# A change to a kernel

A Trainium2 kernel in raw Bass. Each change is traced through the code before it is run; then its result is given, and at the end why.

## The inputs

From the reference program:

~~~python
kernel_name = 'mk_adj_ffn_d4_adj_256_16a8cf'
~~~

The reference program's inputs, by name, type and shape:

~~~text
x: float32 [2708, 256]
adj: float32 [2708, 2708]
L0_gnn_W: float32 [256, 512]
L0_ffn_router_w: float32 [32, 256]
L0_ffn_router_b: float32 [32]
L0_ffn_W1: float32 [32, 256, 64]
L0_ffn_b1: float32 [32, 64]
L0_ffn_W2: float32 [32, 64, 256]
L0_ffn_b2: float32 [32, 256]
L1_gnn_W1: float32 [256, 256]
L1_gnn_b1: float32 [256]
L1_gnn_W2: float32 [256, 256]
L1_gnn_b2: float32 [256]
L1_gnn_W3: float32 [256, 256]
L1_gnn_b3: float32 [256]
L1_gnn_g1: float32 [256]
L1_gnn_be1: float32 [256]
L1_gnn_g2: float32 [256]
L1_gnn_be2: float32 [256]
L1_gnn_g3: float32 [256]
L1_gnn_be3: float32 [256]
L1_ffn_gate_w: float32 [256, 8]
L1_ffn_gate_b: float32 [8]
L1_ffn_W1: float32 [8, 256, 512]
L1_ffn_b1: float32 [8, 512]
L1_ffn_W2: float32 [8, 512, 256]
L1_ffn_b2: float32 [8, 256]
L2_gnn_W_proj: float32 [256, 256]
L2_gnn_b_proj: float32 [256]
L2_gnn_W_gcn: float32 [256, 256]
L2_gnn_b_gcn: float32 [256]
L2_ffn_Wg: float32 [256, 8]
L2_ffn_bg: float32 [8]
L2_ffn_bias: float32 [8]
L2_ffn_W1: float32 [8, 256, 512]
L2_ffn_b1: float32 [8, 512]
L2_ffn_W2: float32 [8, 512, 256]
L2_ffn_b2: float32 [8, 256]
L3_gnn_Wm: float32 [256, 256]
L3_gnn_al: float32 [64]
L3_gnn_ar: float32 [64]
L3_ffn_sW1: float32 [256, 256]
L3_ffn_sb1: float32 [256]
L3_ffn_sW2: float32 [256, 128]
L3_ffn_sb2: float32 [128]
L3_ffn_sW3: float32 [128, 256]
L3_ffn_sb3: float32 [256]
L3_ffn_eW1: float32 [4, 256, 128]
L3_ffn_eb1: float32 [4, 128]
L3_ffn_eW2: float32 [4, 128, 64]
L3_ffn_eb2: float32 [4, 64]
L3_ffn_eW3: float32 [4, 64, 256]
L3_ffn_eb3: float32 [4, 256]
L3_ffn_gW: float32 [256, 4]
L3_ffn_gb: float32 [4]
~~~

## The kernel

This version passes the check below. Parts that the changes do not touch are left out, as marked.

~~~python
from contextlib import ExitStack
import numpy as np
import concourse.bass as bass
from concourse import mybir
F32 = mybir.dt.float32
F16 = mybir.dt.float16
ALU = mybir.AluOpType
ACT = mybir.ActivationFunctionType
AX = mybir.AxisListType
N = 2708
D = 256
P = 128
KT = -(-N // P)
NP = KT * P
FT = D // P
CH = 6
CW = 452
# ... lines 18 to 21 left out
PR = KT // 2
LN_EPS = 1e-5
HEADS, HF = 4, 64
# ... lines 25 to 57 left out
def build(nc, io):
    ctx = ExitStack()
    with ctx:
# ... lines 61 to 66 left out
        XX = sb("XX", [P, KT * D])
        R2 = sb("R2", [P, KT * (HS + D) // 2])
        BIG = sb("BIG", [P, 7 * SLOT + 2048])
# ... lines 70 to 79 left out
        def pslot(u):
            return BIG[:, u * SLOT:(u + 1) * SLOT].bitcast(F16).rearrange("p (h k c) -> p h k c", h=2, k=KT)
        def aslot(u):
            return BIG[:, u * SLOT:(u + 1) * SLOT].rearrange("p (k c) -> p k c", k=KT)
# ... lines 84 to 121 left out
        which = sb("which", [P, 2 * KT], F16)
# ... lines 123 to 198 left out
            def wait(self, eng, n, count):
                if count > 0:
                    eng.wait_ge(self[n], self.base[n] + count)
# ... lines 202 to 242 left out
        def const_dve(v):
# ... lines 244 to 253 left out
            v.tensor_tensor(rowl[:, :], rowsf[:, :], rowh[:, :], ALU.subtract).then_inc(LC["v"], 1)
            v.tensor_tensor(b2l[:, :, :].rearrange("p a b -> p (a b)"), b2f[:, :],
                            b2h[:, :, :].rearrange("p a b -> p (a b)"), ALU.subtract).then_inc(LC["v"], 1)
# ... lines 257 to 262 left out
        class Weights:
# ... lines 264 to 276 left out
            def act(self, act, first=0, last=None):
                for b in range(first, self.n if last is None else last):
                    m = self.base + b
                    act.wait_ge(WS[f"ld{m % 4}"], 16 * (m // 4) + 16)
                    act.activation(self.hi[:, self.at(b)], wstage[:, m % 4, 0:self.width], ACT.Copy).then_inc(WS["hi"], 1)
            def pool(self, pool):
                for b in range(self.n):
                    m = self.base + b
                    pool.wait_ge(WS["hi"], m + 1)
                    pool.tensor_tensor(self.lo[:, self.at(b)], wstage[:, m % 4, 0:self.width], self.hi[:, self.at(b)],
                                       ALU.subtract).then_inc(WS["lo"], 1)
# ... lines 288 to 297 left out
            def act(self, act, first=0, last=None):
                pass
            def pool(self, pool):
                pass
        class LaterWeights:
# ... lines 303 to 322 left out
            def high(self, act, s, g):
                for b in (2 * g, 2 * g + 1):
                    m = self.base + b
                    act.wait_ge(WS[f"ld{m % 4}"], 16 * (m // 4) + 16)
                    s.wait(act, f"w{b % 4}", 16 * (b // 4))
                    act.activation(self.cut[:, b % 4, 0, :], self.raw[:, b % 4, :], ACT.Copy).then_inc(WS["hi"], 1)
            def low(self, pool):
                for b in range(self.N):
                    m = self.base + b
                    pool.wait_ge(WS["hi"], m + 1)
                    pool.tensor_tensor(self.cut[:, b % 4, 1, :], self.raw[:, b % 4, :], self.cut[:, b % 4, 0, :], ALU.subtract)\
                        .then_inc(WS["lo"], 1)
# ... lines 335 to 346 left out
        def root_act(act, q, n, s):
            k = ac.inc(act.activation(nrt[:, 5, q:q + n], mvt[:, q:q + n, 1], ACT.Ln, bias=eps[:, 0:1]))
            act.wait_ge(ac.sem, k)
            act.activation(nrt[:, 0, q:q + n], nrt[:, 5, q:q + n], ACT.Exp, scale=-0.5).then_inc(s["le"], 1)
        def root_pool(pool, q, n, s):
            k = po.inc(pool.tensor_scalar(nrt[:, 5, q:q + n], mvt[:, q:q + n, 1], LN_EPS, None, ALU.add))
            pool.wait_ge(po.sem, k)
            pool.tensor_tensor(nrt[:, 0, q:q + n], nrt[:, 5, q:q + n], mhalf[:, 0:n], ALU.pow).then_inc(s["le"], 1)
        def newton(v, q, n, last=True):
            r = nrt[:, 0, q:q + n]
            k = dv.inc(v.scalar_tensor_tensor(nrt[:, 1, q:q + n], mvt[:, q:q + n, 1], LN_EPS, r, ALU.add, ALU.mult))
            v.wait_ge(dv.sem, k)
            k = dv.inc(v.scalar_tensor_tensor(nrt[:, 2, q:q + n], nrt[:, 1, q:q + n], -0.5, r, ALU.mult, ALU.mult))
            v.wait_ge(dv.sem, k)
            op = v.scalar_tensor_tensor(nrt[:, 3, q:q + n], nrt[:, 2, q:q + n], 1.5, r, ALU.add, ALU.mult)
            if not last:
                return op
            v.wait_ge(dv.sem, dv.inc(op))
            return v.scalar_tensor_tensor(nrt[:, 4, q:q + n], mvt[:, q:q + n, 0], -1.0, nrt[:, 3, q:q + n],
                                          ALU.mult, ALU.mult)
# ... lines 367 to 375 left out
        def low_half(v, s, j, b):
            s.wait(v, "xh", j + 1)
            v.tensor_tensor(xtp[:, j % 2, 1, :, :], ps[:, b, :].rearrange("p (q c) -> p q c", q=4), xtp[:, j % 2, 0, :, :],
                            ALU.subtract).then_inc(s["xl"], 1)
# ... lines 380 to 383 left out
        def scales(v, s, j):
            s.wait(v, "le", j + 1)
            newton(v, 2 * (j % 3), 2).then_inc(s["rs"], 1)
        def normals(act, s, j):
            s.wait(act, "rs", j + 1)
# ... lines 389 to 400 left out
        def high_half(act, s, j, b):
            s.wait(act, "t", j + 1)
            s.wait(act, "mm", j - 1)
            act.activation(xtp[:, j % 2, 0, :, :], ps[:, b, :].rearrange("p (q c) -> p q c", q=4), ACT.Copy)\
               .then_inc(s["xh"], 1)
        class S0:
            def __init__(self):
                self.st = Stage("seq", tx=PR, xe=PR, ag=PR, le=PR, rs=PR, y=PR, t=PR, xh=PR, xl=PR, mm=PR, xa=PR,
                                hh=PR, hl=PR)
                self.done = [self.st.end("hl")]
            def pe(self, pe):
# ... lines 412 to 438 left out
                for i in range(PR + 3):
                    if i + 1 < PR:
                        turn_in(i + 1)
                    if 0 <= i - 3 < PR:
# ... lines 443 to 449 stand in the diff
                def rows_in(i):
                    s.wait(act, "tx", i + 1)
                    act.activation(x[:, pair(i), :], bank2(2 + i % 2), ACT.Copy).then_inc(s["xe"], 1)
                rows_in(0)
                for i in range(PR + 4):
# ... lines 455 to 457 left out
                    if 0 <= j < PR:
                        s.wait(act, "mm", j + 1)
                        b = 4 + 2 * (j % 2)
                        act.activation(HAh[:, pair(j), 0:D], ps[:, b:b + 2, D:2 * D], ACT.Copy).then_inc(s["hh"], 1)
# ... lines 462 to 465 left out
                        root_act(act, 2 * (i % 3), 2, s)
                    if i == 1:
                        W[0].act(act)
# ... lines 469 to 477 stand in the diff
                    k = None
                    j = i - 5
                    if 0 <= j < PR:
# ... lines 481 to 483 left out
                        v.tensor_tensor(HAl[:, pair(j), :], ps[:, b:b + 2, D:2 * D], HAh[:, pair(j), 0:D], ALU.subtract)\
# ... lines 485 to 489 left out
                    if 0 <= i - 3 < PR:
                        low_half(v, s, i - 3, (i - 3) % 2)
                    if i < PR:
# ... lines 493 to 498 stand in the diff
                self.st = Stage("seq", g0=n + 16, g1=n + 16, g2=n, g3=n, ta=PR, ag=PR, le=PR, rs=PR, y=PR, t=PR, xh=PR, xl=PR,
                                mm=PR, nn=PR, hh=PR, hl=PR)
                self.experts, self.route = experts, route
# ... lines 502 to 530 left out
            def act(self, act):
                s = self.st
                for i in range(PR + 4):
                    j = i - 4
                    if 0 <= j < PR:
                        s.wait(act, "mm", j + 1)
                        act.activation(nrow[:, pair(j), :], bank2(4 + j % 2), ACT.Copy).then_inc(s["nn"], 1)
# ... lines 538 to 601 left out
        class C1:
            GR = -(-PR // 2)
            xg4 = XX[:, 0:2048].bitcast(F16).rearrange("p (u h f t c) -> p u h f t c", u=2, h=2, f=FT, t=4)
            th = XX[:, 2048:3072].rearrange("p (m n) -> p m n", m=FT)
            h2 = XX[:, 3072:5120].bitcast(F16).rearrange("p (u h m t c) -> p u h m t c", u=2, h=2, m=FT, t=4)
            def __init__(self, experts, before):
                n = 16 * (KT // 4)
                self.st = Stage("seq", d0=n + 16, d1=n + 16, d2=n, d3=n, ta=PR, ag=PR, le=PR, rs=PR, y=PR, t=PR, xh=PR, xl=PR,
                                fm=self.GR, th=self.GR, h2h=self.GR, h2l=self.GR, mm=PR, hh=PR, hl=PR)
# ... lines 611 to 623 left out
            def pe(self, pe):
                s = self.st
                after(pe, self.experts, W[2], *self.before)
                def project(g):
                    n = self.tiles(g)
                    s.wait(pe, "xl", min(2 * g + 2, PR))
                    s.wait(pe, "th", g)
# ... lines 631 to 649 left out
                for i in range(PR + 8):
                    j = i - 3
                    if 0 <= j < PR and (j % 2 == 1 or j == PR - 1):
                        project(j // 2)
                    if 0 <= i - 7 < PR:
# ... lines 655 to 661 stand in the diff
                for i in range(PR + 9):
                    j = i - 8
                    if 0 <= j < PR:
                        s.wait(act, "mm", j + 1)
                        act.activation(HAh[:, pair(j), 0:D], bank2(6 + j % 2), ACT.Copy).then_inc(s["hh"], 1)
                    j = i - 2
                    if 0 <= j < PR:
# ... lines 669 to 672 left out
                        act.activation(out, ps[:, 2 + j % 2, :].rearrange("p (a f c) -> p a f c", a=2, f=FT), ACT.Copy)\
                           .then_inc(s["xh"], 1)
                    j = i - 4
                    if 0 <= j < PR and (j % 2 == 1 or j == PR - 1):
# ... lines 677 to 680 left out
                        for m in range(FT):
                            op = act.activation(self.th[:, m, 0:n * P], ps[:, 4 + m, 0:n * P], ACT.Tanh,
                                                bias=cols[:, b0 + m:b0 + m + 1])
                        op.then_inc(s["th"], 1)
                        s.wait(act, "th", g + 1)
                        s.wait(act, "mm", 2 * g - 2)
                        act.activation(self.h2[:, g % 2, 0, :, 0:n, :], self.th[:, :, 0:n * P].rearrange("p m (t c) -> p m t c", c=P),
# ... lines 688 to 694 stand in the diff
                    j = i - 9
                    if 0 <= j < PR:
                        s.wait(v, "hh", j + 1)
                        v.tensor_tensor(HAl[:, pair(j), :], bank2(6 + j % 2), HAh[:, pair(j), 0:D], ALU.subtract)\
# ... lines 699 to 702 left out
                    if 0 <= j < PR:
                        g = j // 2
                        s.wait(v, "xh", j + 1)
                        ts = slice(2 * (j % 2), 2 * (j % 2) + 2)
                        hi, lo = (self.xg4[:, g % 2, h, :, ts, :].rearrange("p f a c -> p a f c") for h in range(2))
                        v.tensor_tensor(lo, ps[:, 2 + j % 2, :].rearrange("p (a f c) -> p a f c", a=2, f=FT), hi, ALU.subtract)\
# ... lines 709 to 717 left out
                    j = i - 5
                    if 0 <= j < PR and (j % 2 == 1 or j == PR - 1):
                        g = j // 2
                        n = self.tiles(g)
# ... lines 722 to 727 stand in the diff
                n = 16 * (KT // 4)
                self.st = Stage("seq", d0=n + 16, d1=n + 16, d2=n, d3=n, ta=PR, ag=PR, le=PR, rs=PR, y=PR, t=PR, xh=PR, xl=PR,
                                tx=PR, xe=PR, pz=2, mm=PR, hh=PR, fm=len(self.SPREAD), nn=len(self.SPREAD))
                self.experts = experts
                self.done = [self.st.end(n) for n in ("xl", "xe", "pz", "mm", "hh", "nn")]
# ... lines 733 to 735 left out
            def pe(self, pe):
# ... lines 737 to 764 left out
                def spread(i):
                    c, h = self.SPREAD[i]
                    s.wait(pe, "nn", i)
                    cs = slice(c * CW, (c + 1) * CW)
# ... lines 769 to 786 left out
            def act(self, act):
                s = self.st
                after(act, self.experts)
                for i in range(PR + 4):
                    j = i - 4
                    if 0 <= j < PR:
                        s.wait(act, "mm", j + 1)
                        act.activation(x[:, pair(j), :], bank2(4 + j % 2), ACT.Copy).then_inc(s["hh"], 1)
                    k = {6: (0,), 7: (1, 2), 8: (3,), 9: (4, 5), 10: (6,), 11: (7,)}.get(i, ())
                    for z in k:
                        c, h = self.SPREAD[z]
                        s.wait(act, "fm", z + 1)
                        act.activation(GAT.first(h)[:, c * CW:(c + 1) * CW], ps[:, 7, 0:CW], ACT.Copy, scale=-0.8)\
                           .then_inc(s["nn"], 1)
                    j = i - 2
                    if 0 <= j < PR:
                        s.wait(act, "tx", j + 1)
                        act.activation(self.columns(xT, j), self.tile(j % 2), ACT.Copy).then_inc(s["xe"], 1)
                        s.wait(act, "t", j + 1)
                        act.activation(self.columns(XH, j), self.tile(2 + j % 2), ACT.Copy).then_inc(s["xh"], 1)
# ... lines 807 to 836 left out
        class Rows:
# ... lines 838 to 842 left out
            def turn(self, pe, s, t, done):
                s.wait(pe, "rl", t + 1)
                s.wait(pe, "xv", t - 1)
                for q in range(4):
                    mm = pe.transpose(ps[:, 2 + t % 2, 0:D].bitcast(F16)[:, q * P:(q + 1) * P],
                                      row[:, t % 3, q * P:(q + 1) * P], ident16[:, :])
                mm.then_inc(s["t"], 1)
            def logits(self, pe, s, t):
                E = self.E
                s.wait(pe, "xv", t + 1)
                out = ps[:, 6 + t // PR, t % PR * E:(t % PR + 1) * E]
                for f in range(FT):
                    w = self.w + f * E
                    mm3(pe, out, xt[:, t % 4, f, :], xt[:, t % 4, 2 + f, :], WH[:, w:w + E], WLo[:, w:w + E], start=f == 0)
                for i, r in enumerate(self.rows):
                    a, n = _ROWS[r]
                    pe.matmul(out, ones16[:, 0:P], rowh[:, a:a + n], start=False, stop=False)
                    mm = pe.matmul(out, ones16[:, 0:P], rowl[:, a:a + n], start=False, stop=i == len(self.rows) - 1)
                mm.then_inc(s["lg"], 1)
            def high(self, act, s, t, turned):
                s.wait(act, "rs", t + 1)
                act.activation(yln[:, t % 4, :], x[:, t, :], ACT.Identity, bias=nrt[:, 4, t % 4:t % 4 + 1],
                               scale=nrt[:, 3, t % 4:t % 4 + 1]).then_inc(s["y"], 1)
                if t >= 3:
                    s.wait(act, f"sr{t % 3}", 16 * (t // 3))
                    s.wait(act, "t", turned + t - 2)
                s.wait(act, "y", t + 1)
                act.activation(row[:, t % 3, 0:D], yln[:, t % 4, :], ACT.Copy).then_inc(s["rh"], 1)
            def low(self, v, s, t):
                s.wait(v, "rh", t + 1)
                v.tensor_tensor(row[:, t % 3, D:2 * D], yln[:, t % 4, :], row[:, t % 3, 0:D], ALU.subtract).then_inc(s["rl"], 1)
            def away(self, act, s, t, turned):
                s.wait(act, "t", turned + t + 1)
                s.wait(act, "lg", t - 3)
                act.activation(xt[:, t % 4, :, :].rearrange("p q c -> p (q c)"), ps[:, 2 + t % 2, 0:D].bitcast(F16), ACT.Copy)\
                   .then_inc(s["xv"], 1)
                act.dma_start(xrows[t * P:(t + 1) * P, :], row[:, t % 3, :]).then_inc(s[f"sr{t % 3}"], 16)
# ... lines 880 to 883 left out
        def zero_tail(pool, s):
            t = KT - 1
            s.wait(pool, "lo", t - 2)
            pool.memset(aslot(4 + t % 3)[:, :, NC - t * P:P], 0.0).then_inc(s["zp"], 1)
        class P0:
            def __init__(self, flow):
                self.rows = Rows(E0, 4 * D, ["router_b"])
                self.st = Stage("seq", **{f"d{4 + u}": 16 * len(range(u, KT, 3)) for u in range(3)},
                                **{f"w{u}": 16 * len(range(u, KT, 4)) for u in range(4)},
                                hi=KT, lo=KT, used=KT, ev=KT, ag=KT, le=KT, t=KT, zp=1, **Rows.totals())
                self.flow = flow
                self.done = [self.st.end(n) for n in ("sr0", "sr1", "sr2", "w0", "w1", "w2", "w3", "lg")]
                self.freed = [self.st.end(n) for n in ("used", "w0", "w1", "w2", "w3")]
            def pool(self, pool):
                zero_tail(pool, self.st)
            def load(self, sp, t):
                s = self.st
                dst = aslot(4 + t % 3)
# ... lines 902 to 904 left out
            def sp(self, sp):
                s = self.st
                for t in range(KT):
                    s.wait(sp, "lo", t + 1)
                    sp.dma_start(scratch[t], pslot(t % 4)).then_inc(s[f"w{t % 4}"], 16)
                    if t + 3 < KT:
                        self.load(sp, t + 3)
            def pe(self, pe):
                s, rows = self.st, self.rows
                for t in range(KT):
                    s.wait(pe, "lo", t + 1)
                    s.wait(pe, "ev", t - 1)
                    pr = pslot(t % 4)
                    out = ps[:, t % 2, :]
                    for k in range(KT):
                        if t == 0 and k % 2 == 0:
                            self.flow.st.wait(pe, "hl", k // 2 + 1)
                        if t >= 2 and k == 4:
                            rows.turn(pe, s, t - 2, 0)
                        if t >= 2 and k == 13:
                            rows.logits(pe, s, t - 2)
                        mm = three(pe, out, pr, k, HAh, HAl, D + 1, k == 0, k == KT - 1)
                    mm.then_inc(s["used"], 1)
# ... lines 928 to 933 stand in the diff
                    s.wait(act, f"d{4 + t % 3}", 16 * (t // 3) + 16)
                    if t == KT - 1:
                        s.wait(act, "zp", 1)
                    if t >= 4:
# ... lines 938 to 945 stand in the diff
                    if 0 <= t - 1 < KT:
# ... lines 947 to 953 stand in the diff
                def split(t):
                    s.wait(v, "hi", t + 1)
                    v.tensor_tensor(pslot(t % 4)[:, 1], aslot(4 + t % 3), pslot(t % 4)[:, 0], ALU.subtract).then_inc(s["lo"], 1)
                def take(t):
                    acc = ps[:, t % 2, :]
                    s.wait(v, "used", t + 1)
# ... lines 960 to 962 left out
                    k = dv.inc(v.reciprocal(rdt[:, 1, t % 4:t % 4 + 1], rdt[:, 0, t % 4:t % 4 + 1]))
                    v.wait_ge(dv.sem, k)
                    v.scalar_tensor_tensor(x[:, t, :], acc[:, 0:D], rdt[:, 1, t % 4:t % 4 + 1], x[:, t, :], ALU.mult, ALU.add)\
# ... lines 966 to 973 stand in the diff
                        statistics(v, s, t - 1, (t - 1) % 4)
# ... lines 975 to 981 stand in the diff
        class P1:
            def __init__(self, flow, free, kept):
                self.rows = Rows(E1, 6 * D, ["gate_b"])
                T3 = 3 * KT
                self.st = Stage("seq", **{f"d{u}": 16 * T3 // 6 for u in range(6)}, d6=16 * KT, cb=KT,
                                used=T3, e1=T3, ev=T3, ag=T3 + KT, le=T3 + KT, ny=2 * KT, xh=2 * KT, xl=2 * KT, mm=2 * KT,
# ... lines 988 to 991 left out
                self.freed = [self.st.end("used"), self.st.end("rl"), self.st.end("cb")]
                self.counted = [self.st.end("cb")]
            def sp(self, sp):
                s = self.st
                after(sp, self.free, self.kept)
                for n in range(3 * KT):
                    s.wait(sp, "used", n - 5)
                    sp.dma_start(pslot(n % 6), scratch[n % KT]).then_inc(s[f"d{n % 6}"], 16)
# ... lines 1000 to 1008 left out
            def pe(self, pe):
                s, rows, T3 = self.st, self.rows, 3 * KT
# ... lines 1011 to 1020 left out
                def turn(m):
                    s.wait(pe, "ny", m + 1)
                    s.wait(pe, "xl", m - 1)
                    for f in range(FT):
                        mm = pe.transpose(ps[:, 2 + m % 2, f * P:(f + 1) * P], nrow[:, m % KT, f * P:(f + 1) * P], ident[:, :])
                    mm.then_inc(s["t"], 1)
# ... lines 1027 to 1036 left out
                for n in range(T3):
# ... lines 1038 to 1060 left out
                    mm.then_inc(s["used"], 1)
# ... lines 1062 to 1064 left out
            def act(self, act):
                s, rows = self.st, self.rows
                def raw(m):
                    s.wait(act, "used", m + 1)
# ... lines 1069 to 1080 left out
                for i in range(3):
                    s.wait(act, "gm", i + 1)
                    act.activation(gbe[:, i, :, :].rearrange("p w n -> p (w n)"), ps[:, 5 + i, :], ACT.Copy).then_inc(s["gb"], 1)
                s.wait(act, "gm", 4)
                act.activation(bgh[:, :], ps[0:1, 4, 0:D], ACT.Copy).then_inc(s["gb"], 1)
# ... lines 1086 to 1110 left out
            def dve(self, v):
                s, rows = self.st, self.rows
# ... lines 1113 to 1126 left out
                def right(m):
                    t, (h, l) = m % KT, self.H[m // KT + 1]
                    s.wait(v, "hh", m + 1)
                    v.scalar_tensor_tensor(l[:, t, :], ps[:, 4 + m % 2, 0:D], dinv[:, t:t + 1], h[:, t, 0:D], ALU.mult, ALU.subtract)\
                     .then_inc(s["hl"], 1)
                def norm(m, q):
                    t, i = m % KT, m // KT
                    k = dv.inc(v.scalar_tensor_tensor(yln[:, t % 4, :], nrow[:, t, :], mvt[:, q, 0:1], gbe[:, i, 0, :],
                                                      ALU.subtract, ALU.mult))
# ... lines 1136 to 1142 left out
                for m in range(3 * KT):
# ... lines 1144 to 1151 left out
                    s.wait(v, "le", m + 1 if m < 2 * KT else 2 * KT + 2 * t + 1)
                    v.wait_ge(dv.sem, dv.inc(newton(v, q, 1, last=False)))
                    op = norm(m, q)
                    if m < 2 * KT:
# ... lines 1156 to 1159 left out
                        v.tensor_tensor(xt[:, m % 4, 2:4, :], ps[:, 2 + m % 2, 0:D].rearrange("p (f c) -> p f c", f=FT),
                                        xt[:, m % 4, 0:2, :], ALU.subtract).then_inc(s["xl"], 1)
# ... lines 1162 to 1168 left out
                        count(m // 3)
                    s.wait(v, "le", 2 * KT + 2 * t + 2)
                    newton(v, t % 4, 1).then_inc(s["rs"], 1)
                    rows.low(v, s, t)
# ... lines 1173 to 1179 stand in the diff
                self.freed = [self.st.end("used")]
            def sp(self, sp):
                s = self.st
                after(sp, self.free, self.top)
                def loads(src):
                    src = src.rearrange("(k p) i -> p k i", p=P)
                    for t in range(KT):
                        s.wait(sp, "lo", t - 2)
                        cols = min(P, NC - t * P)
                        sp.dma_start(aslot(4 + t % 3)[:, :, 0:cols], src[:, :, t * P:t * P + cols]).then_inc(s[f"d{4 + t % 3}"], 16)
# ... lines 1190 to 1193 left out
            def pe(self, pe):
                s, rows = self.st, self.rows
                for t in range(KT):
                    s.wait(pe, "lo", t + 1)
                    s.wait(pe, "ev", t - 1)
                    pr = pslot(t % 4)
                    out = ps[:, t % 2, :]
# ... lines 1201 to 1214 stand in the diff
                s = self.st
                for t in range(KT + 1):
                    if t >= 1:
                        s.wait(pool, "ag", t)
# ... lines 1219 to 1275 stand in the diff
                self.A = 1 if kind == "argmax" else 2
                self.J = TILES[E]
                self.st = Stage("route", lm=1, v=0, a={"argmax": 0, "softmax": 2, "top2": 2}[kind], mk=1, rk=1, oh=1, ix=1,
                                cw=1, sel=16 if i == 0 else 16 * 9)
# ... lines 1280 to 1319 left out
            def act(self, act):
                s = self.st
                for z, n in self.prod.freed:
                    act.wait_ge(z, n)
                ahead = {"argmax": 0, "softmax": 0, "top2": 16}[self.kind]
                F[self.i].act(act, 0, ahead)
                if self.kind == "softmax":
                    s.wait(act, "a", 1)
                    act.activation(self.view(1), self.view(1), ACT.Exp).then_inc(s["a"], 1)
                if self.kind == "top2":
                    s.wait(act, "a", 1)
                    act.activation(sm[:, 3, :, :], sm[:, 3, :, :], ACT.Exp).then_inc(s["a"], 1)
                F[self.i].act(act, ahead)
                after(act, self.prod)
                W[self.i + 1].act(act)
            def dve(self, v):
# ... lines 1336 to 1420 left out
                high, low = (hl16[:, i, 0:A * KT] for i in range(2))
# ... lines 1422 to 1462 left out
            def dve(self, v):
                s = self.st
                v.scalar_tensor_tensor(degs[:, KT - 1:KT], padbig[:, :], 1.0 / 16384, degs[:, KT - 1:KT], ALU.mult, ALU.add)\
                 .then_inc(s["d"], 1)
                s.wait(v, "r", 1)
                v.wait_ge(dv.sem, dv.inc(v.tensor_tensor(dtmp[:, 0, :], degs[:, :], dinv[:, :], ALU.mult)))
                k = dv.inc(v.scalar_tensor_tensor(dtmp[:, 1, :], dtmp[:, 0, :], -0.5, dinv[:, :], ALU.mult, ALU.mult))
                v.wait_ge(dv.sem, k)
                v.scalar_tensor_tensor(dinv[:, :], dtmp[:, 1, :], 1.5, dinv[:, :], ALU.add, ALU.mult).then_inc(s["ok"], 1)
# ... lines 1472 to 1479 left out
            def dve(self, v):
                s = self.st
                for z, n in self.prod.counted:
                    v.wait_ge(z, n)
                v.tensor_reduce(many_f[:, 0:1], cnt[:, :], AX.X, ALU.max).then_inc(s["mx"], 1)
# ... lines 1485 to 1489 left out
        class Experts:
# ... lines 1491 to 1521 left out
            def weights_high(self, act, b):
# ... lines 1523 to 1525 left out
                act.activation(LATER.cut[:, b % 4, 0, :], LATER.raw[:, b % 4, :], ACT.Copy).then_inc(s["rh"], 1)
# ... lines 1527 to 1565 left out
            def pe(self, pe):
# ... lines 1567 to 1574 left out
                def turn(j):
                    u = j % 2
                    s.wait(pe, f"g{j % 4}", 16 * (j // 4) + 16)
                    s.wait(pe, "xf", j - 1)
                    for i in range(4):
                        mm = pe.transpose(ps[:, u, 0:D].bitcast(F16)[:, i * P:(i + 1) * P],
                                          xg[:, j % 4, i * P:(i + 1) * P], ident16[:, :])
                    mm.then_inc(s["t3"], 1)
# ... lines 1583 to 1619 left out
            def act(self, act):
# ... lines 1621 to 1628 left out
                def hidden(j):
# ... lines 1630 to 1641 left out
                    act.activation(hh[:, u, 0:HT, :], hact[:, u, 0:HT, :], ACT.Copy).then_inc(s["hi"], 1)
# ... lines 1643 to 1654 left out
            def dve(self, v, between=None):
                s, HT, J = self.st, self.HT, self.J
                def low(j):
                    u = j % 2
                    s.wait(v, "hi", j + 1)
                    v.tensor_tensor(hl[:, u, 0:HT, :], hact[:, u, 0:HT, :], hh[:, u, 0:HT, :], ALU.subtract).then_inc(s["lo"], 1)
# ... lines 1661 to 1676 left out
        class TopRows:
# ... lines 1678 to 1682 left out
            A, F, S, E, O = (BIG[:, i * NP:(i + 1) * NP] for i in range(5))
# ... lines 1684 to 1699 left out
            def act(self, act):
                s = self.st
                with self.branch(act):
                    with act.Fori(0, KT) as t:
                        act.wait_ge(s["f"], t + 1)
                        act.activation(self.F, self.F, ACT.Tanh).then_inc(s["th"], 1)
# ... lines 1706 to 1714 left out
            def dve(self, v):
                s = self.st
                A, F, S, E, O = self.A, self.F, self.S, self.E, self.O
                cand, bit, trial, ge = (bits[:, i, :] for i in range(4))
                left, n = room[:, 0, :], room[:, 1, :]
                with self.branch(v), v.Fori(0, KT) as t:
# ... lines 1721 to 1731 left out
                    v.wait_ge(s["th"], t + 1)
# ... lines 1733 to 1765 left out
        class Gates:
# ... lines 1767 to 1792 left out
            def act(self, act):
                s = self.st
                M = self.view(1)
                s.wait(act, "a", 1)
                act.activation(M, M, ACT.Exp).then_inc(s["a"], 1)
                s.wait(act, "a", 3)
                act.activation(sm[:, 3, :, :], sm[:, 3, :, :], ACT.Exp).then_inc(s["a"], 1)
                for g in range(self.groups):
                    n = min(4 * P, NP - 4 * P * g)
                    s.wait(act, "tr", g + 1)
                    act.activation(cwh[0:self.E, 4 * P * g:4 * P * g + n], ps[0:self.E, 2 + g % 2, 0:n], ACT.Copy)\
                       .then_inc(s["hi"], 1)
            def dve(self, v):
# ... lines 1806 to 1848 left out
                for g in range(self.groups):
# ... lines 1850 to 1852 left out
                    v.tensor_tensor(cwl[0:E, cs], ps[0:E, 2 + g % 2, 0:n], cwh[0:E, cs], ALU.subtract).then_inc(s["lo"], 1)
        class LN:
            def __init__(self, name, src, before, gamma=None):
                self.st = Stage("seq", mean=CH, d=CH, sq=CH, var=CH, sd=2 * CH, rs=CH, nt=2 * CH, y=CH, g=CH * (gamma is not None),
                                hi=CH, lo=CH + 2)
# ... lines 1858 to 1886 left out
            def dve(self, v):
                after(v, *self.before)
                s = self.st
                v.sem_inc(s["lo"], 2)
# ... lines 1891 to 1897 left out
                def scale(c, u):
                    v.wait_ge(s["rs"], s.at("rs") + c + 1)
# ... lines 1900 to 1902 left out
                    v.scalar_tensor_tensor(ln_sd[:, u, :], ln_r2[:, u, :], 3.0, ln_sd[:, u, :],
                                           ALU.subtract, ALU.mult).then_inc(s["nt"], 1)
# ... lines 1905 to 1909 left out
                def low(c, u):
                    v.wait_ge(s["hi"], s.at("hi") + c + 1)
                    y = ln_d[:, u, :, :] if self.gamma is None else self.src[:, :, chunk(c)]
                    v.tensor_tensor(XL[:, :, chunk(c)], y, XH[:, :, chunk(c)], ALU.subtract).then_inc(s["lo"], 1)
# ... lines 1914 to 1924 left out
            def act(self, act):
# ... lines 1926 to 1928 left out
                def square(c, u):
                    act.wait_ge(s["d"], s.at("d") + c + 1)
                    act.activation(ln_sq[:, u, :, :], ln_d[:, u, :, :], ACT.Square).then_inc(s["sq"], 1)
                def root(c, u):
# ... lines 1933 to 1938 left out
                    act.activation(ln_r2[:, u, :], ln_sd[:, u, :], ACT.Square).then_inc(s["rs"], 1)
                def high(c, u):
                    act.wait_ge(s["y"], s.at("y") + c + 1)
                    y = ln_d[:, u, :, :]
                    if self.gamma is not None:
                        g0, b0 = self.gamma
                        y = self.src[:, :, chunk(c)]
                        for f in range(FT):
                            op = act.activation(self.src[:, f, chunk(c)], ln_d[:, u, f, :], ACT.Identity,
                                                scale=cols[:, g0 + f:g0 + f + 1], bias=cols[:, b0 + f:b0 + f + 1])
                        op.then_inc(s["g"], 1)
                        act.wait_ge(s["g"], s.at("g") + c + 1)
                    act.activation(XH[:, :, chunk(c)], y, ACT.Copy).then_inc(s["hi"], 1)
# ... lines 1952 to 1962 left out
        class GAT:
# ... lines 1964 to 2031 left out
            A = BIG[:, 12 * THIRD:14 * THIRD].rearrange("p (u n) -> p u n", u=2)
# ... lines 2033 to 2056 left out
            def pe(self, pe):
# ... lines 2058 to 2068 left out
                for x in range(3):
                    def body(n, k, u, turn):
# ... lines 2071 to 2073 left out
                        for c in range(2):
                            cs = slice(c * CW, (c + 1) * CW)
                            for h in range(HEADS):
                                if start and x and h % 2 == 0:
                                    pe.wait_ge(s["ev"], 2 * (x - 1) + h // 2 + 1)
                                rs = slice(h % 2 * HF, h % 2 * HF + HF)
# ... lines 2080 to 2087 left out
                        mm.then_inc(s["used"], 1)
                    self.steps(pe, x, body, first={1: turn_scores})
            def act(self, act):
# ... lines 2091 to 2106 left out
                zp = gv[:, 3, :]
                def body(n, k, u, turn):
                    if not (isinstance(n, int) and n < 2):
                        act.wait_ge(s["used"], n - 1)
# ... lines 2111 to 2113 left out
                    act.activation(self.G[:, u, 4 * HF:].rearrange("p (h c) -> p h c", h=HEADS),
                                   zp[:, dyn(HEADS * k, HEADS)].rearrange("p (h o) -> p h o", o=1).to_broadcast([P, HEADS, 32]),
                                   ACT.Copy).then_inc(s["gg"], 1)
                def release(x):
                    act.wait_ge(s["used"], KT * (x + 1))
# ... lines 2119 to 2122 left out
                    for p in range(2):
                        act.activation(self.NUM[:, p, :].rearrange("p (c n) -> p c n", c=2), ps[:, 2 * p:2 * p + 2, 0:CW],
                                       ACT.Copy).then_inc(s["ev"], 1)
# ... lines 2126 to 2130 left out
                def spread(x):
                    act.wait_ge(s["nt"], 2 * x + 2)
                    for h in range(HEADS):
                        src, dst = self.halves(h)
                        for d in dst:
                            act.activation(self.IB[d, h // 2, :], self.INV[src], ACT.Copy).then_inc(s["sp"], 1)
# ... lines 2137 to 2155 left out
            def dve(self, v):
# ... lines 2157 to 2187 left out
                def body(n, k, u, turn, x):
                    v.wait_ge(s[f"a{u}"], turn * 16 + 16)
                    if not (isinstance(n, int) and n < 2):
                        v.wait_ge(s["used"], n - 1)
# ... lines 2192 to 2200 left out
                def take(x):
                    v.wait_ge(s["used"], KT * (x + 1))
                    v.tensor_scalar(self.DEN.rearrange("p (c n) -> p c n", c=2), ps[:, 4:6, 0:CW], 1e-37, None, ALU.max)\
                     .then_inc(s["den"], 1)
                def refine(x):
# ... lines 2206 to 2208 left out
                    v.scalar_tensor_tensor(self.INV, self.DEN, 2.0, self.INV, ALU.subtract, ALU.mult).then_inc(s["nt"], 1)
                def apply(x):
# ... lines 2211 to 2214 left out
                    for p in range(2):
                        v.wait_ge(s["nm"], 2 * x + p + 1)
                        xs = xT[:, p, x * THIRD:(x + 1) * THIRD]
                        v.tensor_tensor(xs, xs, self.NUM[:, p, :], ALU.subtract).then_inc(s["out"], 1)
# ... lines 2219 to 2227 left out
        class FFN3:
# ... lines 2229 to 2233 left out
            hi = BIG[:, W3N + 9 * CW:W3N + 9 * CW + 9 * CW // 2].bitcast(F16).rearrange("p (t n) -> p t n", t=9)
# ... lines 2235 to 2286 left out
            def act(self, act):
                after(act, *self.before)
                s = self.st
                with act.Fori(0, CH) as c:
                    for i in range(9):
                        act.wait_ge(s["hm"], c * 9 + i + 1)
                        act.activation(self.a[:, i, :], ps[:, self.bank[i], 0:CW], ACT.Relu, bias=self.bias(i))\
                           .then_inc(s["ha"], 1)
                        if i < 7:
                            act.wait_ge(s["ha"], c * 9 + i + 1)
                            src = self.a[:, i, :]
                        else:
                            act.wait_ge(s["hw"], c * 2 + i - 6)
                            src = self.hwx[:, i - 7, :]
                        act.activation(self.hi[:, i, :], src, ACT.Copy).then_inc(s["hi"], 1)
            def dve(self, v):
                after(v, *self.before)
                s = self.st
                with v.Fori(0, CH) as c:
                    for i in range(9):
                        src = self.a[:, i, :]
                        if i >= 7:
                            v.wait_ge(s["ha"], c * 9 + i + 1)
                            v.wait_ge(s["bc"], c + 1)
                            src = self.hwx[:, i - 7, :]
                            v.tensor_tensor(src, self.a[:, i, :], ps[:, 3 + i - 7, 0:CW], ALU.mult).then_inc(s["hw"], 1)
                        v.wait_ge(s["hi"], c * 9 + i + 1)
                        v.tensor_tensor(self.lo[:, i, :], src, self.hi[:, i, :], ALU.subtract).then_inc(s["lo"], 1)
                    v.wait_ge(s["yd"], c + 1)
                    for f in range(FT):
                        x = xT[:, f, chunk(c)]
                        op = v.tensor_tensor(x, x, ps[:, 6 + f, 0:CW], ALU.add)
                    op.then_inc(s["ev"], 1)
        class LastWeights(Weights):
            def pool(self, pool):
                for b in range(self.n):
                    m = self.base + b
                    pool.wait_ge(WS[f"ld{m % 4}"], 16 * (m // 4) + 16)
                    pool.tensor_copy(self.hi[:, self.at(b)], wstage[:, m % 4, 0:self.width]).then_inc(WS["hi"], 1)
                    pool.wait_ge(WS["hi"], m + 1)
                    pool.tensor_tensor(self.lo[:, self.at(b)], wstage[:, m % 4, 0:self.width], self.hi[:, self.at(b)],
                                       ALU.subtract).then_inc(WS["lo"], 1)
        s0 = S0()
        p0 = P0(s0)
        r0 = Route(0, E0, "argmax", p0)
        deg = Degrees(p0)
        e0 = Experts(0, E0, E0 * H0, _COLS["L0_b1"], ACT.Relu, r0)
        c0 = C0(e0, r0)
        p1 = P1(c0, e0, p0)
# ... lines 2336 to 2339 left out
        c1 = C1(e1, [top])
        p2 = P2(c1, e1, top)
        r2 = Route(2, E1, "top2", p2)
# ... lines 2343 to 2351 left out
        def _(sp):
            first_loads(sp)
            for t in range(3):
                p0.load(sp, t)
            const_loads(sp)
            p0.sp(sp)
# ... lines 2358 to 2363 left out
            c1.sp(sp)
            p2.sp(sp)
# ... lines 2366 to 2369 left out
            after(sp, gat)
            f3.sp(sp)
            after(sp, ffn3)
            sp.dma_start(io["out"], xT[:, :, 0:NC]).then_inc(out_done, 16)
# ... lines 2374 to 2380 stand in the diff
            after(act, deg)
            c0.act(act)
            p1.act(act)
# ... lines 2384 to 2390 stand in the diff
            c2.act(act)
            gat.act(act)
            ln3.act(act)
            gate3.act(act)
# ... lines 2395 to 2401 stand in the diff
            e0.dve(v)
            c0.dve(v)
            p1.dve(v)
            many_rows.dve(v)
            r1.dve(v)
# ... lines 2407 to 2413 stand in the diff
            c2.dve(v)
            gat.dve(v)
            ln3.dve(v)
# ... lines 2417 to 2419 left out
        def _(pool):
            const_pool(pool)
            s0.pool(pool)
            p0.pool(pool)
# ... lines 2424 to 2430 left out
            c1.pool(pool)
            p2.pool(pool)
# ... lines 2433 to 2438 left out
        def _(pe):
            s0.pe(pe)
            p0.pe(pe)
# ... lines 2442 to 2448 left out
            c1.pe(pe)
            p2.pe(pe)
# ... lines 2451 to 2534 left out
~~~

## The check

Each version is built for the chip and then run in the instruction-level simulator with its race detector on. The run must end, and the outputs must be finite and agree with the reference within bounds. A version can fail by a data race, a semaphore race, a deadlock, NaN or inf, wrong values, a read of memory that it has not written, or a refusal by the build. The simulator fills memory that was never written with NaN and refuses most reads of bytes that still belong to an earlier tile. The race detector takes semaphore waits and drains, with what follows from them, as order. Queue order serves between TensorE's matmuls and transposes, except in the row-tile case below; on another engine it does not order a compute instruction's write after an earlier compute instruction's read, whatever the distance. It also counts as data races, when nothing orders them, two engines on one PSUM bank and 32-partition quadrant, reads included; two matmuls from different row tiles of one tiling mode into one bank and quadrant; and two Pool instructions in which different Q7 cores both read or both write the same 16 partitions, the cores being counted from each operand's start partition. A wait on an engine's compute instruction covers its earlier compute instructions. Most reads of SBUF or PSUM bytes last written under another tensor's name are refused, padding included.

## Change 1, to the kernel above

~~~diff
--- before.py
+++ after.py
@@ -443,7 +443,7 @@
                         linear(i - 3)
                     if 0 <= i - 1 < PR:
                         turns(pe, s, i - 1, (i - 1) % 2)
-            def act(self, act):
+            def act(self, act, beside):
                 s = self.st
                 act.preload_act_table_set("natural_log_exp_and_others")
                 act.wait_ge(LC["v"], 3)
@@ -469,9 +469,11 @@
                     if 0 <= i - 1 < PR:
                         act.wait_ge(s["xe"], s.at("xe") + i)
                         normals(act, s, i - 1)
+                    if i >= 6 and i < 14:
+                        beside.early_high(act, (i - 6) // 2, i % 2)
             def pool(self, pool):
                 W[0].pool(pool)
-            def dve(self, v):
+            def dve(self, v, beside):
                 s = self.st
                 const_first(v)
                 for i in range(PR + 5):
@@ -493,6 +495,8 @@
                         aggregates(v, s, i, k)
                     if 0 <= i - 1 < PR:
                         scales(v, s, i - 1)
+                    if i >= 8 and i < 16:
+                        beside.early_low(v, (i - 8) // 2, i % 2)
         class C0:
             def __init__(self, experts, route):
                 n = 16 * (KT // 4)
@@ -655,7 +659,7 @@
                         linear(i - 7)
                     if 0 <= i - 1 < PR:
                         turns(pe, s, i - 1, 2 + (i - 1) % 2)
-            def act(self, act):
+            def act(self, act, filter):
                 s = self.st
                 after(act, *self.before)
                 b0 = _COLS["b_proj"]
@@ -688,7 +692,11 @@
                                        ACT.Copy).then_inc(s["h2h"], 1)
                     if 0 <= i - 1 < PR:
                         normals(act, s, i - 1)
-            def dve(self, v):
+                    if i == PR + 2:
+                        filter.tanh(act, 0)
+                    if i == PR + 5:
+                        filter.first_part(act, 0)
+            def dve(self, v, filter):
                 s = self.st
                 after(v, *self.before)
                 for i in range(PR + 10):
@@ -722,6 +730,8 @@
                         s.wait(v, "h2h", g + 1)
                         v.tensor_tensor(self.h2[:, g % 2, 1, :, 0:n, :], self.th[:, :, 0:n * P].rearrange("p m (t c) -> p m t c", c=P),
                                         self.h2[:, g % 2, 0, :, 0:n, :], ALU.subtract).then_inc(s["h2l"], 1)
+                    if i == PR + 2:
+                        filter.square(v, 0)
         class C2:
             SPREAD = [(c, h) for c in range(2) for h in range(HEADS)]
             def __init__(self, experts):
@@ -928,6 +938,19 @@
                 for t in (KT - 2, KT - 1):
                     rows.turn(pe, s, t, 0)
                     rows.logits(pe, s, t)
+            def early_high(self, act, t, h):
+                self.st.wait(act, f"d{4 + t % 3}", 16 * (t // 3) + 16)
+                ks = slice(h * KT // 2, (h + 1) * KT // 2)
+                op = act.activation(pslot(t % 4)[:, 0, ks], aslot(4 + t % 3)[:, ks], ACT.Copy)
+                if h:
+                    op.then_inc(self.st["hi"], 1)
+            def early_low(self, v, t, h):
+                if h == 0:
+                    self.st.wait(v, "hi", t + 1)
+                ks = slice(h * KT // 2, (h + 1) * KT // 2)
+                op = v.tensor_tensor(pslot(t % 4)[:, 1, ks], aslot(4 + t % 3)[:, ks], pslot(t % 4)[:, 0, ks], ALU.subtract)
+                if h:
+                    op.then_inc(self.st["lo"], 1)
             def act(self, act):
                 s, rows = self.st, self.rows
                 def split(t):
@@ -938,8 +961,6 @@
                         s.wait(act, "used", t - 3)
                         s.wait(act, f"w{t % 4}", 16 * (t // 4))
                     act.activation(pslot(t % 4)[:, 0], aslot(4 + t % 3), ACT.Copy).then_inc(s["hi"], 1)
-                for t in range(3):
-                    split(t)
                 for t in range(KT + 2):
                     if 0 <= t - 2 < KT:
                         rows.away(act, s, t - 2, 0)
@@ -947,7 +968,7 @@
                         s.wait(act, "ag", t)
                         root_act(act, (t - 1) % 4, 1, s)
                         rows.high(act, s, t - 1, 0)
-                    if t + 3 < KT:
+                    if t and t + 3 < KT:
                         split(t + 3)
             def dve(self, v):
                 s, rows = self.st, self.rows
@@ -966,8 +987,6 @@
                      .then_inc(s["ev"], 1)
                     s.wait(v, "ev", t + 1)
                 const_dve(v)
-                for t in range(2):
-                    split(t)
                 for t in range(KT + 1):
                     if t >= 1:
                         take(t - 1)
@@ -975,7 +994,7 @@
                     if t >= 1:
                         s.wait(v, "le", t)
                         newton(v, (t - 1) % 4, 1).then_inc(s["rs"], 1)
-                    if t + 2 < KT:
+                    if t >= 2 and t + 2 < KT:
                         split(t + 2)
                     if t >= 1:
                         rows.low(v, s, t - 1)
@@ -1173,7 +1192,7 @@
         class P2:
             def __init__(self, flow, free, top):
                 self.rows = Rows(E1, 4 * D, ["bg", "bias"])
-                self.st = Stage("seq", **{f"d{4 + u}": 16 * len(range(u, KT, 3)) for u in range(3)}, r=KT, th=KT, zp=1,
+                self.st = Stage("seq", **{f"d{4 + u}": 16 * len(range(u, KT, 3)) for u in range(3)}, r=KT, nn=KT, zp=1,
                                 hi=KT, lo=KT, used=KT, ev=KT, ag=KT, le=KT, t=KT, **Rows.totals())
                 self.flow, self.free, self.top = flow, free, top
                 self.done = [self.st.end(n) for n in ("sr0", "sr1", "sr2", "lg")]
@@ -1201,14 +1220,14 @@
                     for k in range(KT):
                         if t == 0 and k % 2 == 0:
                             self.flow.st.wait(pe, "hl", k // 2 + 1)
-                        if t >= 2 and k == 10:
-                            rows.turn(pe, s, t - 2, 0)
-                        if t >= 2 and k == 18:
-                            rows.logits(pe, s, t - 2)
+                        if t >= 3 and k == 6:
+                            rows.turn(pe, s, t - 3, 0)
+                        if t >= 3 and k == 14:
+                            rows.logits(pe, s, t - 3)
                         three(pe, out, pr, k, HAh, HAl, D, k == 0, False)
                     pe.matmul(out[:, 0:D], ones16[:, 0:P], bgh[:, :], start=False, stop=False)
                     pe.matmul(out[:, 0:D], ones16[:, 0:P], bgl[:, :], start=False, stop=True).then_inc(s["used"], 1)
-                for t in (KT - 2, KT - 1):
+                for t in range(KT - 3, KT):
                     rows.turn(pe, s, t, 0)
                     rows.logits(pe, s, t)
             def pool(self, pool):
@@ -1219,57 +1238,61 @@
                         root_pool(pool, (t - 1) % 4, 1, s)
                     if t == KT - 5:
                         zero_tail(pool, s)
+            def tanh(self, act, t):
+                a = aslot(4 + t % 3)
+                self.st.wait(act, "r", t + 1)
+                act.activation(a, a, ACT.Tanh).then_inc(self.st["nn"], 1)
+            def first_part(self, act, t):
+                s = self.st
+                s.wait(act, "nn", t + 1)
+                s.wait(act, "used", t - 3)
+                act.activation(pslot(t % 4)[:, 0], aslot(4 + t % 3), ACT.Copy).then_inc(s["hi"], 1)
             def act(self, act):
                 s, rows = self.st, self.rows
-                def split(t):
-                    a = aslot(4 + t % 3)
-                    s.wait(act, "r", t + 1)
-                    act.activation(a, a, ACT.Tanh).then_inc(s["th"], 1)
-                    s.wait(act, "th", t + 1)
-                    s.wait(act, "used", t - 3)
-                    act.activation(pslot(t % 4)[:, 0], a, ACT.Copy).then_inc(s["hi"], 1)
-                for t in range(3):
-                    split(t)
-                for t in range(KT + 2):
+                for t in (1, 2):
+                    self.tanh(act, t)
+                    self.first_part(act, t)
+                for t in range(KT + 3):
+                    if 0 <= t - 3 < KT:
+                        rows.away(act, s, t - 3, 0)
+                    if t + 3 < KT:
+                        self.tanh(act, t + 3)
+                        self.first_part(act, t + 3)
                     if 0 <= t - 2 < KT:
-                        rows.away(act, s, t - 2, 0)
-                    if t + 3 < KT:
-                        split(t + 3)
-                    if 0 <= t - 1 < KT:
-                        rows.high(act, s, t - 1, 0)
+                        rows.high(act, s, t - 2, 0)
                 act.preload_act_table_set("natural_log_exp_and_others")
+            def square(self, v, t):
+                s, a = self.st, aslot(4 + t % 3)
+                s.wait(v, f"d{4 + t % 3}", 16 * (t // 3) + 16)
+                if t == KT - 1:
+                    s.wait(v, "zp", 1)
+                v.scalar_tensor_tensor(a, a, 0.0, a, ALU.max, ALU.mult).then_inc(s["r"], 1)
             def dve(self, v):
                 s, rows = self.st, self.rows
-                def square(t):
-                    s.wait(v, f"d{4 + t % 3}", 16 * (t // 3) + 16)
-                    a = aslot(4 + t % 3)
-                    if t == KT - 1:
-                        s.wait(v, "zp", 1)
-                    v.scalar_tensor_tensor(a, a, 0.0, a, ALU.max, ALU.mult).then_inc(s["r"], 1)
                 def split(t):
                     s.wait(v, "hi", t + 1)
                     v.tensor_tensor(pslot(t % 4)[:, 1], aslot(4 + t % 3), pslot(t % 4)[:, 0], ALU.subtract).then_inc(s["lo"], 1)
-                for t in range(3):
-                    square(t)
                 split(0)
+                self.square(v, 1)
+                self.square(v, 2)
                 split(1)
-                square(3)
-                for t in range(KT + 1):
-                    if t >= 1:
+                self.square(v, 3)
+                for t in range(KT + 2):
+                    if 1 <= t <= KT:
                         s.wait(v, "used", t)
                         v.scalar_tensor_tensor(x[:, t - 1, :], ps[:, (t - 1) % 2, 0:D], 0.0, x[:, t - 1, :], ALU.max, ALU.add)\
                          .then_inc(s["ev"], 1)
                         s.wait(v, "ev", t)
                         statistics(v, s, t - 1, (t - 1) % 4)
+                    if t >= 2:
+                        s.wait(v, "le", t - 1)
+                        newton(v, (t - 2) % 4, 1).then_inc(s["rs"], 1)
                     if t + 2 < KT:
                         split(t + 2)
-                    if t >= 1:
-                        s.wait(v, "le", t)
-                        newton(v, (t - 1) % 4, 1).then_inc(s["rs"], 1)
                     if t + 4 < KT:
-                        square(t + 4)
-                    if t >= 1:
-                        rows.low(v, s, t - 1)
+                        self.square(v, t + 4)
+                    if t >= 2:
+                        rows.low(v, s, t - 2)
         class Route:
             def __init__(self, i, E, kind, prod):
                 self.i, self.E, self.kind, self.prod = i, E, kind, prod
@@ -2374,7 +2397,7 @@
             sp.wait_ge(out_done, 16)
         @block.scalar
         def _(act):
-            s0.act(act)
+            s0.act(act, p0)
             p0.act(act)
             r0.act(act)
             e0.act(act)
@@ -2384,7 +2407,7 @@
             r1.act(act)
             e1.act(act)
             top.act(act)
-            c1.act(act)
+            c1.act(act, p2)
             p2.act(act)
             r2.act(act)
             e2.act(act)
@@ -2395,7 +2418,7 @@
             ffn3.act(act)
         @block.vector
         def _(v):
-            s0.dve(v)
+            s0.dve(v, p0)
             p0.dve(v)
             r0.dve(v)
             deg.dve(v)
@@ -2407,7 +2430,7 @@
             many_rows.answer(v)
             e1.dve(v)
             top.dve(v)
-            c1.dve(v)
+            c1.dve(v, p2)
             p2.dve(v)
             r2.dve(v)
             e2.dve(v, gat.scores)
~~~

### Trace

**Step 1. The hunks in order.**
- S0.act takes `beside`. For i = 6..13 it calls `early_high(act, (i-6)//2, i%2)`: aslot 4–6, pslot 0–3, semaphores d4–d6 and hi.
- S0.dve for i = 8..15 calls `early_low`: pslot low halves, lo.
- C1.act adds `tanh(0)` at i = 13 and `first_part(0)` at i = 16. C1.dve adds `square(0)` at i = 13: aslot(4), pslot(0), r, nn, hi.
- P0 gains the two early methods. P0.act drops split 0–3, and P0.dve drops split 0–3.
- P2's stage replaces `th` by `nn`. PE turns and logits lag three tiles, at k = 6 and 14, with a three-tile tail.
- P2.act and P2.dve are reordered with `high`, `newton` and `low` lagging two tiles and `away` three.
- The calls pass `p0` and `p2`.

**Step 2. Coverage of P0's tiles.** N = 2708 gives KT = 22, PR = 11. The act loop is range(15): i = 6,7 → t 0 (h 0,1), up to i = 12,13 → t 3. The DVE loop is range(16): i = 8,9 → t 0, up to i = 14,15 → t 3. P0.act's first split is now `split(4)` at t = 1, and P0.dve's first is `split(4)` at t = 2. No tile is missed or doubled. `h * KT // 2` gives slices 0:11 and 11:22. Both operands are [128, 11, 128], SBUF on both sides, with the same dtypes as the whole-tile form.

**Step 3. Is one hi or lo per tile enough?** hi comes from the h = 1 instruction. A wait on an engine's compute instruction covers its earlier compute instructions, so the first half is included. `early_low` waits for hi t+1 at h = 0, and its h = 1 half follows that wait. SP waits for lo t+1 before storing pslot(t) and before load t+3 overwrites the slot. That covers both DVE halves and, through hi, both act reads. Closed.

**Step 4. Do act and DVE in S0 wait in a circle?** `normals` in act's trip i waits for rs i, produced by `scales(i-1)` in DVE trip i, ahead of its `early_low`. DVE trip 8 waits for hi 1 from act trip 7, which needs only DVE trip 7. DVE trip 14 needs act trip 13. Act trip 12 waits d4 ≥ 32: `load(3)` needs lo 1 from DVE trip 9. SP is then past `const_loads`, whose body is left out; no printed wait ties it to `const_dve`. No cycle is printed.

**Step 5. Semaphores advanced inside another stage.** S0's names are tx, xe, ag, le, rs, y, t, xh, xl, mm, xa, hh, hl: no hi, lo or d4. C1's names hold `th` but no r, nn, hi, lo or d4. Would P2's tanh still counting on `th` have mixed with C1's? It would, and the change to `nn` closes this. nn is in C0 and C2 too, one before C1 and one built later in the sequence, both incremented by act. The stage total KT matches tanh calls: 0 in C1, 1 and 2 before the loop, 3..21 in it, 22 in all. hi and r also reach 22.

**Step 6. Bytes written early.** The early writes go to BIG slots 0–3 during S0. P0.act previously wrote pslots 0–2 directly after S0.act. S0's printed lines name x, ps, HAh and HAl, not BIG. pslot(3) used to be written after `const_dve` (through lo 1, load 3), and no printed line puts constant staging in slot 3; the allocations are left out. For P2, `tanh(0)` waits r, which waits d4, and SP issues that load after `after(sp, self.free, self.top)`, so pslot(0) is written after e1 and top. C1's printed views use XX.

**Step 7. C1's added waits.** DVE trip 13 needs hh 5 for j = 4, from act trip 12, and h2h g = 3 from act trip 11. So `square(0)` is reached without act trip 13, where `tanh(0)` waits r 1. `first_part(0)` waits nn 1, closing the in-place write then read. used −3 emits nothing.

**Step 8. P2 prologue.** DVE: split 0 (hi 1 from C1), square 1, square 2, split 1 (hi 2), square 3. Act: tanh and first_part 1, 2, then in trip 0 tile 3. square 3 needs d4 32; load 3 needs lo 1 from split 0, already issued. DVE trip 0: split 2, square 4 (load 4 needs lo 2). Trip 1: used 1, split 3 (hi 4 from act trip 0), square 5. No circle.

**Step 9. P2 middle trip, tile j.** DVE trip j+2 needs used j+2, le j+1, and hi j+5 from act trip j+1; square j+6 needs a load after lo j+4, from DVE trip j+1. Its low(j) needs act trip j+2: tanh j+5 (r from DVE trip j+1), first_part j+5 (used j+2), high j (rs j+1, issued earlier in the same DVE trip). PE tile j+3 needs lo j+4 from DVE trip j+1, rl j+1 for the turn, and xv j+1 from away(j) at the start of act trip j+3. Away needs only the turn at k = 6 and lg j−3. All move forward.

**Step 10. Rotating buffers under the longer lag.**
- row has three slots: high(j) waits for sr of the store issued by away(j−3) in act trip j, and for turn j−3 in PE tile j. Both precede act trip j+2's need.
- yln and nrt slot j%4: high(j+4) waits rs j+5, and newton(j+4) follows low(j), which waited for high(j). The pool root for j+4 needs statistics in DVE trip j+5, after newton(j).
- mvt: statistics(j+4) follows the le wait for root j.
- xt: away(j) waits lg j−3. Banks 2 and 3: turn(j) waits xv j−1, so away(j−2) has drained that bank.
- pslot: first_part(t) waits used t−3, so tile t−4 is finished; split follows through hi.

**Step 11. Last trips.** square 21 is in DVE trip 17 and waits zp. Pool waits ag 17, produced earlier in that trip, and lo 19 from trip 16. DVE ends at t = 23 with newton and low 21, act at t = 24 with away 21. high 21 is in act trip 23. PE's tail handles 19, 20, 21. Every total is reached.

**Step 12. Weighing.** No printed line gives a race or a cycle. The riskiest access is the early write of pslot(0) inside C1, closed by the r wait behind d4 and `after(sp, self.free, self.top)`. The early pslot(3) write rests on left-out allocations. The forecast is a pass.

Verdict before the run: it passes the check (chance of passing: 87 in 100).

### Result

The version passed the check. It also gave the right result on a Trainium2 chip.

## Why change 1 passed

A near version failed with a data race:

~~~text
RaceCondition: Single-core race (core 0)
READ(XX) without proper synchronization with prior op WRITE(XX) which is Activation instruction #1351, but this READ is only synchronized with Activation instructions through #1349.
Prior Instruction I-6983 : ACT Activation wait:S[seq_h2l]>=5 out=[dt.float32@XX_set+2048:[[5632, 128], [1, 256]]] in=[dt.float32@ps_set+2048:[[4096, 128], [1, 256]], dt.float32@cols_set+142:[[155, 128], [1, 1]], 1, 0] func=ActivationFunctionType.Tanh 
[cut]
~~~

From that version to this one:

~~~diff
--- before.py
+++ after.py
@@ -1193,5 +1193,5 @@
             def __init__(self, flow, free, top):
                 self.rows = Rows(E1, 4 * D, ["bg", "bias"])
-                self.st = Stage("seq", **{f"d{4 + u}": 16 * len(range(u, KT, 3)) for u in range(3)}, r=KT, th=KT, zp=1,
+                self.st = Stage("seq", **{f"d{4 + u}": 16 * len(range(u, KT, 3)) for u in range(3)}, r=KT, nn=KT, zp=1,
                                 hi=KT, lo=KT, used=KT, ev=KT, ag=KT, le=KT, t=KT, **Rows.totals())
                 self.flow, self.free, self.top = flow, free, top
@@ -1242,8 +1242,8 @@
                 a = aslot(4 + t % 3)
                 self.st.wait(act, "r", t + 1)
-                act.activation(a, a, ACT.Tanh).then_inc(self.st["th"], 1)
+                act.activation(a, a, ACT.Tanh).then_inc(self.st["nn"], 1)
             def first_part(self, act, t):
                 s = self.st
-                s.wait(act, "th", t + 1)
+                s.wait(act, "nn", t + 1)
                 s.wait(act, "used", t - 3)
                 act.activation(pslot(t % 4)[:, 0], aslot(4 + t % 3), ACT.Copy).then_inc(s["hi"], 1)
~~~

The easiest place to break is `C1.act` at i = 13. There `filter.tanh(act, 0)` is queued between C1's tanh for g = 4 (same trip) and its tanh for g = 5 (i = 14, j = 10). In the near version P2's tanh incremented `s["th"]`, the count C1 also uses. After g = 4 that count was 5 and `tanh(0)` could make it 6. C1's `s.wait(act, "th", g + 1)` for g = 5 then asked for 6 and was met before C1's own Tanh had finished.

The message fits. The write is a Tanh into `XX` at 2048, the start of `self.th`, 256 columns wide, as for the two tiles of g = 5. The read is synchronized only through Activation #1349, not #1351. The reader is likely the `ACT.Copy` into `self.h2`; its line is cut.

Now `tanh` increments `nn`, and `first_part` waits on `nn`. C1's stage has no `nn`, nor `r` or `hi`, so the early P2 work cannot fill a C1 count. `th` reaches 6 only through g = 5. The counting rule comes from the code, the required order from the message.

The trace in hindsight. The forecast was right. Step 5 decided it: it named the mixing on `th` and the rename that closes it, though without the trip where it bites. Step 7 is false in one place: "DVE trip 13 needs hh 5 for j = 4, from act trip 12, and h2h g = 3 from act trip 11". In trip 13 j = 8 is even, so no h2h wait runs there; the g = 3 wait (count 4) runs in DVE trip 12. The order it concludes still holds. Step 12 ranked the early `pslot(0)` write riskiest, while the near failure was on `th`. Steps 4 and 6 rested partly on left-out lines (`const_loads`, allocations); the pass settles those doubts for the simulator, and the separate chip result was correct.

To carry over. When work of a later stage is moved into an earlier one on the same engine, list the semaphores it increments and check that none is still being counted by the host stage, above all where its increment falls before the host's last one.
